# A change to a kernel

A Trainium2 kernel in raw Bass. Each change is traced through the code before it is run; then its result is given, and at the end why.

## The inputs

From the reference program:

~~~python
kernel_name = 'mk_prb_d2_jaxref_r8_79cd21'
~~~

The reference program's inputs, by name, type and shape:

~~~text
L0_attn_hidden_states: float32 [4, 1024, 128]
L0_attn_Wq: float32 [128, 1024]
L0_attn_bq: float32 [1024]
L0_attn_Wk: float32 [128, 1024]
L0_attn_bk: float32 [1024]
L0_attn_Wv: float32 [128, 1024]
L0_attn_bv: float32 [1024]
L0_attn_Wb: float32 [128, 16]
L0_attn_bb: float32 [16]
L0_attn_Wfd: float32 [128, 16]
L0_attn_bfd: float32 [16]
L0_attn_fast_decay_bias: float32 [16]
L0_attn_Wsd: float32 [128, 16]
L0_attn_bsd: float32 [16]
L0_attn_slow_decay_bias: float32 [16]
L0_attn_Wfg: float32 [128, 16]
L0_attn_bfg: float32 [16]
L0_attn_Wsg: float32 [128, 16]
L0_attn_bsg: float32 [16]
L0_attn_Wg: float32 [128, 1024]
L0_attn_bg: float32 [1024]
L0_attn_onorm_w: float32 [64]
L0_attn_Wo: float32 [1024, 128]
L0_attn_bo: float32 [128]
L0_attn_resonance_flux: float32 []
L0_ffn_w_gate: float32 [352, 128]
L0_ffn_w_up: float32 [352, 128]
L0_ffn_w_down: float32 [128, 352]
L1_attn_y: float32 [2, 256, 128]
L1_attn_Wq: float32 [128, 128]
L1_attn_Wk: float32 [128, 128]
L1_attn_Wv: float32 [128, 128]
L1_attn_Wp: float32 [128, 128]
L1_attn_bp: float32 [128]
L1_ffn_Wg: float32 [128, 8]
L1_ffn_bg: float32 [8]
L1_ffn_W1: float32 [8, 128, 512]
L1_ffn_b1: float32 [8, 512]
L1_ffn_W2: float32 [8, 512, 128]
L1_ffn_b2: float32 [8, 128]
~~~

## The kernel

This version passes the check below. Parts that the changes do not touch are left out, as marked.

~~~python
from contextlib import ExitStack
import concourse.bass as bass
import numpy as np
from concourse import mybir
F32 = mybir.dt.float32
BF16 = mybir.dt.bfloat16
ALU = mybir.AluOpType
ACT = mybir.ActivationFunctionType
AX = mybir.AxisListType.X
ds = bass.ds
P = 128
D = 128
B, L = 4, 1024
T = B * L // P
H0, DK = 16, 64
HD = H0 * DK
INNER = 352
BLOCK = 16
# ... lines 19 to 33 left out
TIES_DOWN = 1.0 - 2.0 ** -22
class Count:
    def __init__(self, eng, sem, per=0):
        self.eng, self.sem, self.per, self.base, self.n = eng, sem, per, 0, 0
# ... lines 38 to 42 left out
    def link(self, ins):
        self.done(ins)
        self.eng.wait_ge(self.sem, self.base + self.n)
    def end(self):
        assert self.n == self.per, (self.n, self.per)
def layer_kernel(nc, a, out):
    ctx = ExitStack()
    with ctx:
# ... lines 51 to 71 left out
        qk_s = nc.dram_tensor("qk_s", (2, 3, P, B * L), BF16, kind="Internal").ap()
        banks = ctx.enter_context(nc.psum_tensor("banks", [P, 8 * 512], F32))
        bank = [banks[:, 512 * n:512 * n + 512] for n in range(8)]
# ... lines 75 to 92 left out
        fc = sb("fc", [P, T * D], scope=s1)
        xn = sb("xn", [P, T, D], scope=s1)
        xq = sb("xq", [P, T, D], scope=s1)
        fa = sb("fa", [P, T * D], scope=s1)
        above_fa = sb("above_fa", [P, T * D], scope=s1)
        fsc = sb("fsc", [P, 2, T * D // BLOCK], scope=s1)
        NW = 6 * P + INNER
        wraw = sb("wraw", [P, NW], scope=s1)
        wqt = sb("wqt", [P, NW], scope=s1)
# ... lines 102 to 104 left out
        silu_g = sb("silu_g", [P, 2, INNER], scope=s1)
        hid = sb("hid", [P, 2, INNER], scope=s1)
        hq = sb("hq", [P, 2, INNER], scope=s1)
        hqT = sb("hqT", [P, 2, 3, P], scope=s1)
        fc_top = fc[:, T * D - NW:T * D]
# ... lines 110 to 193 left out
        S = sb("S", [P, DK, DK], scope=s3)
# ... lines 195 to 254 left out
        earlier = sb("earlier", [P, P], scope=sP)
# ... lines 256 to 292 left out
        wq_done = sem("wq_done")
        wt_done = sem("wt_done")
        wT_done = sem("wT_done")
        xq_done = sem("xq_done")
# ... lines 297 to 302 left out
        hsign_done = sem("hsign_done")
        v_ffn = sem("v_ffn")
        hq_done = sem("hq_done")
        h_turned = sem("h_turned")
        hT_done = sem("hT_done")
        down_done = sem("down_done")
        ffn_added = sem("ffn_added")
# ... lines 310 to 312 left out
        p_sq_q = ffn_added
# ... lines 314 to 320 left out
        p_stored = [sem(f"p_stored{n}") for n in range(2)] + [hq_done, h_turned]
        res_out, res_in = hT_done, down_done
        prj_sems = p_stored[2:4] + [res_out, res_in, ffn_added]
# ... lines 324 to 428 left out
        ln_sems = [hsign_done, wq_done, wt_done, wT_done, xq_done, ld, ld1, sign_done, v_ffn]
# ... lines 430 to 439 left out
        def end_phase(eng):
            phases[eng] = phases.get(eng, 0) + 5
            eng.drain().then_inc(phase, 1)
            eng.wait_ge(phase, phases[eng])
        def tile(buf, i):
            return buf[:, i, :] if isinstance(i, int) else buf[:, ds(i, 1), :].rearrange("p a d -> p (a d)")
        def layernorm(dve, c, src, dst, turned, layer):
            tot, mean, rstd = stats[:, 0, :], stats[:, 1, :], stats[:, 2, :]
            c.link(dve.tensor_reduce(tot, src[:, :, :], AX, ALU.add))
            c.link(dve.tensor_scalar(mean, tot, 1.0 / D, None, ALU.mult))
            c.link(dve.tensor_tensor(dst[:, :, :], src[:, :, :], mean.unsqueeze(2).to_broadcast([P, T, D]), ALU.subtract))
            sq = turned[:, :].rearrange("p (t d) -> p t d", d=D)
            c.link(dve.tensor_tensor(sq, dst[:, :, :], dst[:, :, :], ALU.mult))
            c.link(dve.tensor_reduce(tot, sq, AX, ALU.add))
            dve.tensor_scalar(mean, tot, 1.0 / D, LN_EPS, ALU.mult, ALU.add).then_inc(var_done, 1)
            dve.wait_ge(std_done, layer + 1)
            c.link(dve.reciprocal(rstd, tot))
            c.link(dve.tensor_tensor(dst[:, :, :], dst[:, :, :], rstd.unsqueeze(2).to_broadcast([P, T, D]), ALU.mult))
        FP = T // 2
        gate2, up2 = (banks[:, 512 * n:512 * n + 1024].rearrange("p (y w) -> p y w", y=2)[:, :, 0:INNER] for n in (1, 3))
        down2 = banks[:, 512 * 6:512 * 8].rearrange("p (y w) -> p y w", y=2)[:, :, 0:D]
        turn2 = banks[:, 512 * 6:512 * 8].rearrange("p (y w) -> p y w", y=2)[:, :, P:4 * P]
        STEPS1 = B * H1 // 2
        A_UNITS = [(t, c) for t in range(TB) for c in ((1, 0) if t >= 4 else (0,))]
        B_UNITS = [(j, c) for j in range(TB) for c in ((0, 1) if j < 4 else (1,))]
        UNITS, LAG = len(A_UNITS), 3
        def schedule(s):
            for k in range(UNITS):
                if k == 2:
                    yield "m", s - 1, 0
                if k == 3:
                    yield "t", s - 3, 0
                yield "a", s, k
                if k < LAG:
                    yield "b", s - 2, UNITS - LAG + k
                else:
                    yield "b", s - 1, k - LAG
                if k >= UNITS - TB:
                    yield "v", s - 2, k - (UNITS - TB)
        program = [x for s in range(STEPS1 + 3) for x in schedule(s) if 0 <= x[1] < STEPS1]
        ring = [x for x in program if x[0] in "amb"]
        place = {x: n for n, x in enumerate(ring)}
        def slot(x):
            return place[x] % 3
        def slot_of(x):
            return banks[:, 1024 * slot(x):1024 * slot(x) + 1024].rearrange("p (e w) -> p e w", e=2)
        def wait_slot(eng, x):
            if place[x] >= 3:
                kind, s, k = ring[place[x] - 3]
                if kind == "a":
                    eng.wait_ge(a_read, UNITS * s + k + 1)
                elif kind == "m":
                    eng.wait_ge(m_read, s + 1)
                else:
                    eng.wait_ge(b_read, UNITS * s + k + 1)
        def a_width(k):
            t, c = A_UNITS[k]
            return min(512, (t + 1) * P - 512 * c)
        def b_span(k):
            j, c = B_UNITS[k]
# ... lines 500 to 521 stand in the diff
        tb = inv_mem[:, PT * SUB * SUB:2 * PT * SUB * SUB].rearrange("p (t n) -> p t n", t=PT)
        tt = inv_mem[:, 2 * PT * SUB * SUB:3 * PT * SUB * SUB].rearrange("p (t n) -> p t n", t=PT)
        iprod = inv_mem[:, 3 * PT * SUB * SUB:3 * PT * SUB * SUB + PT * (SUB - 1) * (SUB - 1)]
        PART_AT = 2
        INVERSE = ((1, 2, 3), (4, 5, 6), (7, 8), (9,), (10,), (11,), (12,), (13,), (14,), (15,))
        GROUPS = 4 * T
        MASKS, ZERO_AT = 9, 22
        TILE_IN = 16 * (6 + 3 * NB)
        def first(k):
            return k // 4 % TB == 0
        def later(k):
            return sum(not first(j) for j in range(k + 1))
        def heads(k):
            g = k % 4
            return [(m, 4 * g + m, slice(64 * (m % 2), 64 * (m % 2) + 64), m // 2) for m in range(4)]
        def inverse_of(k, lv):
            if lv == 0:
                return xc0[:, k // 4 % 2, 4 * (k % 4):4 * (k % 4) + 4, :]
            return (xc1, xc2, tw)[lv - 1][:, k % 2, :, :]
        def slot4(k):
            return bank[4 * (k % 2):4 * (k % 2) + 4]
        HALVES = (slice(0, 64), slice(64, 128))
        def quarters(lv):
            return [(0, HALVES[0], HALVES[1])] if lv == LEVELS - 1 else [(b, HALVES[b], HALVES[b]) for b in range(2)]
        def products(k, lv, b):
            at = (0, 0, 256)[lv]
            return slot4(k)[3 - b if lv == 0 else b][:, at:at + 4 * (SUB << lv)]
        def updates(k, lv, b):
            at = (64, 128, 0)[lv]
            return slot4(k)[3 - b if lv == 0 else b][:, at:at + 4 * (SUB << lv)]
        def span4(k, first_bank, banks_):
            at = 512 * (4 * (k % 2) + first_bank)
            return banks[:, at:at + 512 * banks_]
        def chunk_sync(sp):
            pj = proj_s.rearrange("(t p) n -> t p n", p=P)
            def load_part(c):
                for n in range(2):
                    sp.wait_ge(nblk_out[n], 16 * (PT // 2) * (c + 1))
                for j in range(NB):
                    q, part_ = j // 2, slice(SUB * (j % 2), SUB * (j % 2) + SUB)
                    for t in range(PT):
                        sp.dma_start(nb[j:P:NB, t, :].rearrange("h (s o) -> h s o", o=SUB), nblk_s[PT * c + t, q, part_, :, part_].rearrange("s h o -> h s o")).then_inc(nb_in, 16)
            def store_part(c):
                sp.wait_ge(inv_set, 2 * c + 2)
                for kind, src in ((0, tb), (1, tt)):
                    sp.dma_start(blk_s[PT * c:PT * c + PT, kind, :, :, :, :].rearrange("t h j s o -> (h j) t (s o)"), src).then_inc(inv_out, 16)
# ... lines 568 to 591 left out
            for e in range(2):
                for k, src in enumerate((gates_s[H0 + e:2 * H0:2, :], gates_s[2 * H0 + e:3 * H0:2, :], vnorm_s[e:H0:2, :])):
                    for b in range(B):
                        sp.dma_start(bd[64 * e:64 * e + 64, k, b, :], src[:, b * L:b * L + L].rearrange("h (c o) -> h c o", c=TB)).then_inc(bd_in, 16)
# ... lines 596 to 624 left out
            for e in range(2):
                for k, src in enumerate((gam[:, 0], gam[:, 1], cend[:, 0], cend[:, 1])):
                    sp.dma_start(cf_s[e, k].rearrange("g j t o -> (g j) (t o)"), src[64 * e:64 * e + 64].rearrange("p t o -> p (t o)")).then_inc(gate_out, 16)
# ... lines 628 to 668 left out
        def chunk_pool(pool):
# ... lines 670 to 703 left out
            def bound_step(t):
# ... lines 705 to 707 left out
                bs.link(pool.tensor_tensor(bt[:, :, :, :], old, bd[:, 0:2, :, t].unsqueeze(2).to_broadcast([P, 2, 3, B]), ALU.mult))
                bs.link(pool.tensor_tensor(bt[:, :, 2, :], bt[:, :, 2, :], bd[:, 2, :, t].unsqueeze(1).to_broadcast([P, 2, B]), ALU.add))
# ... lines 710 to 733 left out
            def scale_values(k):
# ... lines 735 to 738 left out
                pool.tensor_tensor(nycv[:, k % 2, :, P:2 * P].rearrange("p h (m v) -> p h m v", m=2),
                                  cf[:, i % 2, 32:64].rearrange("p (m h) -> p h m", m=2)[:, 4 * g:4 * g + 4, :].unsqueeze(3).to_broadcast([P, 4, 2, DK]),
                                  qkv_t[:, i % 2, 2 * HD + 256 * g:2 * HD + 256 * g + 256].rearrange("p (h v) -> p h v", v=DK).unsqueeze(2).to_broadcast([P, 4, 2, DK]),
# ... lines 742 to 1035 left out
        def chunk_dve(dve, seq):
# ... lines 1037 to 1040 left out
            for t in range(SUB):
                w = 2 + t
                src, dst = cc[:, t % 2], cc[:, (t + 1) % 2]
                fd_, sd_ = (gu[:, k, :, t].unsqueeze(2).to_broadcast([P, T, w]) for k in range(2))
                fg_, sg_ = (gu[:, k, :, t].unsqueeze(2).to_broadcast([P, T, w + 1]) for k in (2, 3))
                seq.link(dve.tensor_tensor(ca[:, 0, :, 0:w], src[:, 0, :, 0:w], fd_, ALU.mult))
                seq.link(dve.tensor_tensor(ca[:, 1, :, 0:w], src[:, 1, :, 0:w], sd_, ALU.mult))
                seq.link(dve.scalar_tensor_tensor(out=dst[:, 0, :, 0:w], in0=ca[:, 1, :, 0:w], scalar=rf_c[:, 0:1], in1=ca[:, 0, :, 0:w], op0=ALU.mult, op1=ALU.add))
                seq.link(dve.scalar_tensor_tensor(out=dst[:, 1, :, 0:w], in0=ca[:, 0, :, 0:w], scalar=rf_c[:, 0:1], in1=ca[:, 1, :, 0:w], op0=ALU.mult, op1=ALU.add))
                seq.link(dve.tensor_copy(dst[:, :, :, w], one_rf[:, 0:1].unsqueeze(2).to_broadcast([P, 2, T])))
                seq.link(dve.tensor_tensor(ca[:, 0, :, 0:w + 1], dst[:, 0, :, 0:w + 1], fg_, ALU.mult))
                seq.link(dve.tensor_tensor(ca[:, 1, :, 0:w + 1], dst[:, 1, :, 0:w + 1], sg_, ALU.mult))
# ... lines 1053 to 1059 left out
            def inverse_row(c, s_):
# ... lines 1061 to 1063 left out
                seq.link(dve.tensor_tensor(pr, lower_[:, :, s_, 0:s_].unsqueeze(2).to_broadcast(sh), rows[:, :, 0:s_, 0:s_].rearrange("p t j k -> p t k j"), ALU.mult))
# ... lines 1065 to 1086 left out
            for j in range(NB):
                for m in range(2):
# ... lines 1089 to 1094 left out
                    seq.link(dve.tensor_tensor(ca[:, 0, :, 0:SUB], prev[0], pv[:, j, :, 2 * m].unsqueeze(2).to_broadcast(wide), ALU.mult))
                    seq.link(dve.tensor_tensor(ca[:, 1, :, 0:SUB], prev[1], pv[:, j, :, 2 * m + 1].unsqueeze(2).to_broadcast(wide), ALU.mult))
# ... lines 1097 to 1111 left out
            seq.link(dve.tensor_tensor(own, pq[:, 0:NB - 1, :, :].rearrange("p j t q -> p j (t q)"), bmask[:, 1:NB].unsqueeze(2).to_broadcast([P, NB - 1, 4 * T]), ALU.mult))
            seq.link(dve.tensor_reduce(flat, own.rearrange("p j n -> p n j"), AX, ALU.add))
            seq.link(dve.tensor_scalar(yp[:, :, 0:4:3], yp[:, :, 0:4:3], bmask[:, 0:1], None, ALU.add))
            for m in range(2):
                seq.link(dve.tensor_tensor(ca[:, 0, :, 0:SUB], glc[:, :, 0, :], yp[:, :, m].unsqueeze(2).to_broadcast(wide), ALU.mult))
                seq.link(dve.tensor_tensor(ca[:, 1, :, 0:SUB], glc[:, :, 1, :], yp[:, :, 2 + m].unsqueeze(2).to_broadcast(wide), ALU.mult))
# ... lines 1118 to 1123 left out
            def keep_scores(k):
# ... lines 1125 to 1128 left out
                dve.tensor_tensor(stk[:, k % 2, :, 0:P].rearrange("p (k e) t -> p e k t", e=2),
                                  span4(k, 0, 2).rearrange("p (e k w t) -> p e k w t", e=2, w=2, t=P)[:, :, :, 1, :],
                                  umask[:, :].unsqueeze(1).unsqueeze(1).to_broadcast([P, 2, 2, P]), ALU.mult).then_inc(st_set, 1)
# ... lines 1132 to 1140 left out
            def keep_update(k, lv):
# ... lines 1142 to 1150 left out
                for out_, rows, right in quarters(lv):
# ... lines 1152 to 1154 left out
                    else:
                        last = dve.scalar_tensor_tensor(out=inverse_of(k, lv + 1)[right, :, 0:w], in0=inverse_of(k, lv)[right, :, :], scalar=halves[right, lv, 0:1],
                                                        in1=new_, op0=ALU.mult, op1=ALU.subtract)
# ... lines 1158 to 1176 left out
            def new_state(k, step):
# ... lines 1178 to 1181 left out
                if step == 0:
                    dve.wait_ge(z_mm, k + 1)
                if k == 0 and step == 0:
                    dve.wait_ge(pc_in, 32)
                if i % TB == TB - 1:
                    if step == 2:
# ... lines 1188 to 1193 left out
                if step == 0:
                    ch.link(dve.tensor_tensor(zs[:, :, :], st, zz, ALU.add))
                if step < 2:
                    ch.link(dve.tensor_tensor(za[:, step], zv[:, :, step:step + 1, :].to_broadcast(sh), pcv[:, :, :, step:step + 1].to_broadcast(sh), ALU.mult))
# ... lines 1198 to 1202 left out
            def put_output(k, step):
# ... lines 1204 to 1207 left out
                if step == 0:
# ... lines 1209 to 1211 left out
                for e in (0, 1) if step == 0 else ():
                    oq = bk[2 + e][:, 256:512].rearrange("p (h m v) -> p h m v", m=2, v=DK)
                    gm_ = cf[:, n, 0:32].rearrange("p (m h) -> p h m", m=2)[:, 4 * g + e:4 * g + 4:2, :].unsqueeze(3).to_broadcast([P, 2, 2, DK])
                    ch.link(dve.tensor_tensor(oa[:, e:4:2, :, :], oq, gm_, ALU.mult))
                if step == 0:
# ... lines 1217 to 1220 left out
            def check_bound():
# ... lines 1222 to 1226 left out
                for j in range(2):
                    seq.link(dve.tensor_tensor(bh[:, j], cols3[:, :, j, :], bnx[:, :, j].unsqueeze(1).to_broadcast(wide4), ALU.mult))
# ... lines 1229 to 1274 left out
        def capped(eng):
            eng.wait_ge(flag_set, 1)
            flag = eng.value_load(capped_flag[0:1, 0:1], min_val=0, max_val=1)
            return eng.If(flag > 0)
        @block.sync
        def _(sp):
# ... lines 1281 to 1284 left out
            for m, w in enumerate(("w_gate", "w_up")):
                for c in range(3):
                    rows = min(P, INNER - P * c)
                    sp.dma_start(wraw[0:rows, (3 * m + c) * P:(3 * m + c + 1) * P],
                                 a[w][P * c:P * c + rows, :]).then_inc(ld1, 16)
            sp.dma_start(wraw[:, 6 * P:NW], a["w_down"]).then_inc(ld1, 16)
# ... lines 1291 to 1325 left out
            with capped(sp):
                sp.dma_start(rf_col[:, :], a["rf"].partition_broadcast(P)).then_inc(ld3, 16)
                for j in range(2):
                    for b in range(B):
                        p0 = j * B * H0 + b * H0
                        for buf, kind in ((gdec, 1 + j), (gout, 3 + j)):
                            sp.dma_start(buf[p0:p0 + H0, :], gates_s[kind * H0:kind * H0 + H0, b * L:b * L + L]).then_inc(ld3, 16)
# ... lines 1333 to 1351 left out
            for dst, src in ((wq1, a["W1q"]), (wk1, a["W1k"])):
                sp.dma_start(dst[:, :].rearrange("p (h d) -> p h d", d=D1), src.rearrange("p r (e c) -> p (r e) c", e=2)[:, :, 0:D1]).then_inc(ld5, 16)
# ... lines 1354 to 1369 left out
            sp.dma_start(xs_s.rearrange("(t p) d -> p t d", p=P), zero_t[:, :].unsqueeze(1).to_broadcast([P, NT, D])).then_inc(zero_out, 16)
# ... lines 1371 to 1376 left out
            def load_pairs(r, some=range(12)):
# ... lines 1378 to 1380 left out
                for e in range(2):
                    for m in range(6):
                        if 6 * e + m not in some:
                            continue
                        rows = slice(64 * e + D1 * m, 64 * e + D1 * m + D1)
                        for z, level, dst in ((0, of_q[m], q_parts[rows, n, :, :]), (1, of_k[m], k_parts[rows, n, :, :])):
                            src = qk_s[z, level, :, b * L:b * L + L].rearrange("(h d) t -> d h t", d=D1)
                            h = 4 * (r % 4) + e
                            sp.dma_start(dst, src[:, h:h + 3:2, :]).then_inc(qk_in[n], 16)
            sp.wait_ge(xs_out, 16 * T)
            for j in range(NT + 6):
                if j < NT and j % 2 == 0:
                    if j >= 8:
                        sp.wait_ge(xt_mm, j - 6)
                    w = min(2, NT - j)
                    sp.dma_start(xst[:, j // 2 % 4, 0:w, :], xs_t[j:j + w].rearrange("a p d -> p a d")).then_inc(xs_in[j // 2 % 4], 16)
                if j >= 6:
                    sp.wait_ge(y_set, j - 5)
                    sp.dma_start(ys_t[j - 6], ysb[:, (j - 6) % 4, :]).then_inc(y_out[(j - 6) % 4], 16)
                if j == 8:
                    for n in range(4):
                        sp.wait_ge(parts_out[n], 96)
                    sp.wait_ge(qk_init, 10)
                if 8 <= j < 20:
                    load_pairs(0, [j - 8])
            load_pairs(1)
            for r in range(2, STEPS1 // 2):
                load_pairs(r)
            ov = out.rearrange("(t p) d -> p t d", p=P)
            for i in range(T // 4):
                sp.wait_ge(pr_added, i + 1)
                sp.dma_start(ov[:, 4 * i:4 * i + 4, :], res[:, 4 * i:4 * i + 4, :]).then_inc(out_stored, 16)
            sp.wait_ge(out_stored, 16 * (T // 4))
        @block.gpsimd
        def _(pool):
            pool.memset(wraw[:, :], 0.0).then_inc(const_set, 1)
            pool.memset(ident[:, :], 0.0).then_inc(const_set, 1)
            pool.memset(ones_row[:, :], 1.0).then_inc(const_set, 1)
            pool.wait_ge(const_set, 3)
            pool.affine_select(out=ident[:, :], in_=ident[:, :], compare_op=ALU.not_equal, fill=1.0, base=0,
                               pattern=[[-1, P]], channel_multiplier=1).then_inc(const_set, 1)
            pool.memset(ones3[:, :], 1.0).then_inc(bias_set, 1)
            pool.wait_ge(xq_done, 1)
            pool.memset(bias3[:, :], 0.0).then_inc(bias_set, 1)
            pool.wait_ge(ld2, 144)
            split = Count(pool, bias_split)
            split.link(pool.tensor_copy(bias_h[:, 0, :], bias_p[:, :]))
            split.link(pool.tensor_tensor(bias_r[:, 0, :], bias_p[:, :], bias_h[:, 0, :], ALU.subtract))
# ... lines 1429 to 1434 stand in the diff
            for i in range(T + 1):
                if i >= 1:
                    pool.wait_ge(v_prj, i + 1)
                    pool.tensor_tensor(prj_f[:, i - 1, H0:2 * H0], prj_f[:, i - 1, H0:2 * H0], sb_tok[:, i - 1, :], ALU.mult).then_inc(p_sq, 1)
                if i < T:
                    pool.wait_ge(p_silu, 8 * i + 6)
                    if i:
                        pool.wait_ge(p_red, 3 * i)
                    x = prj[:, i % 4, 2 * HD:3 * HD]
                    pool.tensor_tensor(prj_sq[:, 2, :], x, x, ALU.mult).then_inc(p_sq, 1)
            pool.wait_ge(p_silu, 8 * T)
            pool.memset(gl[:, 0:3 * T // 4, :, :], 0.0).then_inc(cc_set, 1)
            pool.wait_ge(p_red, 3 * T)
            pool.memset(gl[:, 3 * T // 4:T, :, :], 0.0).then_inc(cc_set, 1)
            end_phase(pool)
            chunk_pool(pool)
            with capped(pool):
                pool.memset(mix[:, :], 0.0).then_inc(swap_set, 1)
                for n, off in enumerate((64, -64)):
                    pool.wait_ge(swap_set, n + 1)
                    pool.affine_select(out=mix[:, :], in_=mix[:, :], compare_op=ALU.not_equal, fill=1.0, base=off,
                                       pattern=[[-1, P]], channel_multiplier=1).then_inc(swap_set, 1)
                mv = mem_s.rearrange("(b t) (h d) -> b h t d", b=B, h=H0)
                with pool.Fori(0, L // (2 * STEPS)) as i:
                    for n in range(2):
                        pool.wait_ge(stepped[n], i + 1)
                        for b in range(B):
                            pool.dma_start(mv[b, :, ds(i * (2 * STEPS) + n * STEPS, STEPS), :], obuf[b * H0:b * H0 + H0, n, :, :])\
                                .then_inc(o_stored[n], 16)
                for n in range(2):
                    pool.wait_ge(o_stored[n], L // (2 * STEPS) * 64)
            end_phase(pool)
            for x in again:
                pool.sem_clear(x).then_inc(cleared, 1)
            pool.wait_ge(cleared, len(prj_sems) + len(again))
            pool.drain()
            for i in range(T):
                pool.wait_ge(om_in[i % 3], 32 * (i // 3 + 1))
                if i >= 2:
                    pool.wait_ge(og_set, i - 1)
                pool.tensor_tensor(gated[:, i % 2, :], om[:, i % 3, 0, :], om[:, i % 3, 1, :], ALU.mult).then_inc(o_gated, 1)
                if 4 <= i < 8:
                    pool.memset(q_parts[:, i % 2, i // 2 % 2, :], 0.0).then_inc(qk_init, 1)
                elif 8 <= i < 12:
                    pool.memset(k_parts[:, i % 2, i // 2 % 2, :], 0.0).then_inc(qk_init, 1)
                elif 12 <= i < 14:
# ... lines 1481 to 1502 left out
            for s in range(STEPS1):
                for j in range(TB):
                    pool.wait_ge(b_read, UNITS * s + B_UNITS.index((j, j // 4)) + 1)
                    diagonal = probs[:, s % 2, :, prob_at(j):prob_at(j) + P]
                    pool.affine_select(out=diagonal, in_=diagonal, compare_op=ALU.is_ge, fill=0.0, base=0,
                                       pattern=[[0, 2], [1, P]], channel_multiplier=-1).then_inc(diag_cut, 1)
                for t in range(4 * s, min(4 * s + 4, T)):
                    pool.indirect_dma_start(xnT1[:, P * t:P * t + P], None, ys_s[:, :], bass.IndirectOffsetOnAxis(ap=pos_i[:, t:t + 1], axis=0)).then_inc(g_in, 16)
        @block.tensor
        def _(pe):
            pe.wait_ge(const_set, 4)
            pe.wait_ge(wq_done, 1)
            for n in range(6):
                pe.transpose(bank[n // 3][:, P * (n % 3):P * (n % 3 + 1)], wqt[:, P * n:P * (n + 1)], ident[:, :])
            for c in range(3):
                w = min(P, INNER - P * c)
                last = pe.transpose(bank[2][0:w, P * c:P * (c + 1)], wqt[:, 6 * P + P * c:6 * P + P * c + w], ident[:, :])
            last.then_inc(wt_done, 1)
            pe.wait_ge(wT_done, 3)
            def turn_x(p):
                if p == 0:
                    pe.wait_ge(xq_done, 1)
                pe.wait_ge(xT_done, 2 * p)
                for y in range(2):
                    pe.transpose(bank[0][:, P * y:P * y + P], xn[:, 2 * p + y, :], ident[:, :])
                for y in range(2):
                    last = pe.transpose(bank[0][:, 2 * P + P * y:3 * P + P * y], xq[:, 2 * p + y, :], ident[:, :])
                last.then_inc(x_turned, 1)
            def gate_up(p):
                pe.wait_ge(xT_done, 2 * p + 2)
                if p:
                    pe.wait_ge(hid_done, p)
                for n in range(2):
                    for y in range(2):
                        last = pe.matmul(bank[1 + y + 2 * n][:, 0:INNER], xqT[:, y, :], wguT[:, n, 0:INNER], start=True, stop=True)
                    last.then_inc(gu_done, 1)
            def gate_logits(p):
                if p == 0:
                    pe.wait_ge(ld2, 144)
                else:
                    pe.wait_ge(g_raw, 2 * p)
                pe.matmul(bank[5][0:5 * H0, 0:2 * P], wgate[:, :], xnT[:, 2 * P * p:2 * P * p + 2 * P], start=True, stop=True)
                for y in range(2):
                    at = 2 * P + H0 * y
                    last = pe.matmul(bank[5][:, at:at + H0], xnT[:, 2 * P * p + P * y:2 * P * p + P * y + P], wgate[:, 0:H0], start=True, stop=True)
                last.then_inc(g_mm, 1)
# ... lines 1549 to 1554 stand in the diff
                        last = pe.transpose(bank[6 + y][0:w, P + P * c:2 * P + P * c], hq[:, y, P * c:P * c + w], ident[:, :])
# ... lines 1556 to 1562 stand in the diff
                        last = pe.matmul(bank[6 + y][:, 0:D], hqT[0:w, y, c, :], wdT[0:w, c, :], start=(c == 0), stop=(c == 2))
                last.then_inc(down_done, 1)
            turn_x(0)
            gate_up(0)
            turn_x(1)
            gate_logits(0)
            for p in range(FP + 1):
                if p >= 1:
                    turn_hidden(p - 1)
                if p + 1 < FP:
                    gate_up(p + 1)
                if p >= 1:
                    down(p - 1)
                if p + 2 < FP:
                    turn_x(p + 2)
                if p + 1 < FP:
                    gate_logits(p + 1)
            end_phase(pe)
            pe.wait_ge(bias_in, 16)
            for i in range(T):
                for n in range(8):
                    if i:
                        pe.wait_ge(p_silu, 8 * (i - 1) + n + 1)
                    pe.matmul(bank[n], xnT[:, P * i:P * i + P], wproj[:, 512 * n:512 * n + 512], start=True, stop=False)
                    pe.matmul(bank[n], ones3[:, :], bias3[:, 512 * n:512 * n + 512], start=False, stop=True).then_inc(p_mm, 1)
            pe.wait_ge(p_var, 2)
            for t in range(T):
                if t % 4 == 0:
                    pe.wait_ge(p_silu, 8 * (T - 1) + t // 4 + 1)
                if t == T - 4:
                    pe.wait_ge(p_var, 4)
                last = pe.transpose(bank[t // 4][0:H0, P * (t % 4):P * (t % 4) + P], vv[:, t, :], ident[:, :])
                if t % 4 == 3:
                    last.then_inc(vv_turned, 1)
            end_phase(pe)
            chunk_pe(pe)
            with capped(pe):
                pe.wait_ge(r_ready, 1)
                with pe.Fori(0, L // (2 * STEPS)) as i:
                    for s in range(2 * STEPS):
                        pe.wait_ge(updated, 2 * STEPS * i + s + 1)
                        for n in range(8):
                            last = pe.matmul(bank[n], mix[:, :], Snew[:, 512 * n:512 * n + 512], start=True, stop=True)
                        last.then_inc(mixed, 1)
                        if s % STEPS == STEPS - 1:
                            n = s // STEPS
# ... lines 1609 to 1779 left out
        def _(act):
# ... lines 1781 to 1787 left out
            act.copy(wdT[0:INNER - 2 * P, 2, :], bank[2][0:INNER - 2 * P, 2 * P:3 * P]).then_inc(wT_done, 1)
# ... lines 1789 to 1797 left out
            def keep_hidden(p):
                act.wait_ge(h_turned, p + 1)
                act.wait_ge(down_done, p)
                act.copy(hqT[:, :, 0:2, :], turn2[:, :, 0:2 * P].rearrange("p y (c w) -> p y c w", c=2)).then_inc(hT_done, 1)
                act.copy(hqT[0:INNER - 2 * P, :, 2, :], turn2[0:INNER - 2 * P, :, 2 * P:3 * P]).then_inc(hT_done, 1)
# ... lines 1803 to 1810 left out
            for p in range(FP + 1):
                if p >= 1:
                    keep_hidden(p - 1)
                if p + 1 < FP:
                    gate(p + 1)
                if p + 2 < FP:
                    keep_x(p + 2)
                if p + 1 < FP:
                    keep_logits(p + 1)
                if p == FP - 2:
                    act.wait_ge(g_raw, 2 * FP)
# ... lines 1822 to 1853 left out
            with capped(act):
                with act.Fori(0, L // (2 * STEPS)) as i:
                    for s in range(2 * STEPS):
# ... lines 1857 to 1862 left out
                        act.activation(S[:, :, :].rearrange("p k v -> p (k v)"), banks[:, :], ACT.Copy, scale=cap[:, 5:6]).then_inc(state_set, 1)
            end_phase(act)
            for i in range(T + 7):
# ... lines 1866 to 1870 left out
                if 1 <= i <= T:
                    j = i - 1
                    act.wait_ge(o_var, j + 1)
                    act.activation(orn[:, j % 2, :], orn[:, j % 2, :], ACT.Sqrt, bias=on_eps[:, 0:1], scale=1.0 / DK).then_inc(o_std, 1)
# ... lines 1875 to 1917 left out
                        act.wait_ge(parts_out[y % 4], 48)
                    act.copy(parts[:, y % 4, 0, :], banks[:, 1024 * (y % 4):1024 * (y % 4) + 1024]).then_inc(hi_set, 1)
                if y:
                    act.wait_ge(rest_set, y)
                    act.copy(parts[:, (y - 1) % 4, 1, :], rest[:, (y - 1) % 2, :]).then_inc(mid_set, 1)
            def turn_slots(j):
                act.wait_ge(xt_mm, j + 1)
                if j >= 2:
                    act.wait_ge(h_mm, j - 1)
                act.copy(xsT[:, j % 2, :], bank[j % 2][:, 0:P]).then_inc(xt_set, 1)
            for n in range(4):
                act.wait_ge(parts_out[n], 96)
            turn_slots(0)
            for k in range(NT):
                if k + 1 < NT:
                    turn_slots(k + 1)
                if k >= 2:
                    act.wait_ge(e_mm, k - 1)
                act.wait_ge(h_mm, k + 1)
                for c in range(4):
                    act.activation(hT1[:, k % 2, c, :], bank[2 + k % 2][:, P * c:P * c + P], ACT.Silu, bias=wt[:, k % 3, 2 * HID + c:2 * HID + c + 1]).then_inc(h_silu, 1)
            for n in range(4):
                act.wait_ge(y_out[n], 16 * len(range(n, NT, 4)))
            for kind, s, k in program:
                if kind == "b":
                    if k == 0 and s >= 2:
                        act.wait_ge(av2_mm, s - 1)
                    first, end = b_span(k)
                    j = B_UNITS[k][0]
                    at, w = prob_at(j) + first - P * j, end - first
                    act.wait_ge(b_mm, UNITS * s + k + 1)
                    act.activation(probs[:, s % 2, :, at:at + w], slot_of((kind, s, k))[:, :, 0:w], ACT.Exp, scale=D1 ** -0.5).then_inc(b_read, 1)
                elif kind == "m" and s >= 2:
                    keep_values(s - 2)
            for s in range(STEPS1 - 2, STEPS1):
                keep_values(s)
            for g in range(T // 4):
                act.wait_ge(o1_turned, g + 1)
                if g >= 2:
                    act.wait_ge(pr_mm, g - 1)
                act.copy(oT1[:, g % 2, :], bank[g % 2]).then_inc(o1T_set, 1)
        @block.vector
        def _(dve):
            seq = Count(dve, v_seq)
            dve.wait_ge(ld, 64)
# ... lines 1963 to 1972 stand in the diff
                dve.wait_ge(silu_done, p + 1)
                dve.wait_ge(gu_done, 2 * p + 2)
                dve.tensor_tensor(hid[:, :, :], silu_g[:, :, :], up2, ALU.mult).then_inc(hid_done, 1)
            def add_down(p):
                dve.wait_ge(down_done, p + 1)
                dve.tensor_tensor(res[:, 2 * p:2 * p + 2, :], res[:, 2 * p:2 * p + 2, :], down2, ALU.add).then_inc(ffn_added, 1)
# ... lines 1979 to 1991 stand in the diff
                    dve.wait_ge(g_raw, 2 * FP)
                    dve.tensor_tensor(sb_tok[:, :, :], sb_tok[:, :, :], beta_row[:, 0:2 * H0:2].unsqueeze(1).to_broadcast([P, T, H0]), ALU.add).then_inc(b_summed, 1)
                    dve.wait_ge(ld2, 144)
                    dve.tensor_tensor(bgate[:, 2:3], bgate[:, 0:1], bgate[:, 1:2], ALU.add).then_inc(g_bias, 1)
            add_down(FP - 1)
            end_phase(dve)
            for lv in range(LEVELS):
                q = P // (2 * SUB << lv)
                seq.link(dve.tensor_reduce(half4[:, :, 0:q], ident[:, :].rearrange("p (q a t) -> p a q t", q=q, a=2), AX, ALU.add))
                seq.link(dve.tensor_reduce(halves[:, lv, :], half4[:, :, 0:q], AX, ALU.add))
            seq.link(dve.tensor_reduce(bmask[:, :], ident[:, :].rearrange("p (h j) -> p j h", j=NB), AX, ALU.add))
            dve.wait_ge(ld2, 144)
            dve.scalar_tensor_tensor(out=rf_abs[:, :], in0=rf_c[:, :], scalar=-1.0, in1=rf_c[:, :], op0=ALU.mult, op1=ALU.max).then_inc(rf_set, 1)
            seq.link(dve.tensor_scalar(one_rf[:, :], rf_c[:, :], 1.0, None, ALU.add))
            dve.memset(prj_eps[:, :], 1e-6).then_inc(bias_set, 1)
            dve.wait_ge(bias_set, 3)
            dve.wait_ge(sb_root, 1)
            prc = Count(dve, v_prj)
            dve.wait_ge(cleared, len(prj_sems))
            prc.link(dve.tensor_copy(prj_f[:, :, 2 * H0:3 * H0], sb_tok[:, :, :]))
            pv_ = Count(dve, p_var)
            for i in range(T + 1):
                if i == T - 2:
                    dve.wait_ge(p_red, 3 * (T - 4))
                    for _ in range(2):
                        pv_.link(dve.tensor_tensor(vv[:, 0:T - 4, :], vv[:, 0:T - 4, :], sb_tok[:, 0:T - 4, :], ALU.mult))
                if i >= 1:
                    dve.wait_ge(p_std, i)
                    prc.link(dve.reciprocal(prj_f[:, i - 1, 0:2 * H0], prj_n[:, (i - 1) % 2, 1, :]))
                if i < T:
                    dve.wait_ge(p_sq_q, 2 * i + 1)
                    dve.tensor_reduce(prj_n[:, i % 2, 0, 0:H0], prj_sq[:, 0, :].rearrange("p (h d) -> p h d", d=DK), AX, ALU.add).then_inc(p_red, 1)
                if i >= 1:
                    t = i - 1
                    dve.wait_ge(p_sq, 2 * i)
                    qkv3 = prj[:, t % 4, 0:3 * HD].rearrange("p (h d) -> p h d", d=DK)
                    dve.tensor_tensor(qkv3, qkv3, prj_f[:, t, :].unsqueeze(2).to_broadcast([P, 3 * H0, DK]), ALU.mult).then_inc(p_normed, 1)
                if i < T:
                    for w, dst in ((1, prj_n[:, i % 2, 0, H0:2 * H0]), (2, vv[:, i, :])):
                        if w == 1:
                            dve.wait_ge(p_sq_q, 2 * i + 2)
                        else:
                            dve.wait_ge(p_sq, 2 * i + 1)
                        dve.tensor_reduce(dst, prj_sq[:, w, :].rearrange("p (h d) -> p h d", d=DK), AX, ALU.add).then_inc(p_red, 1)
            dve.wait_ge(p_red, 3 * T)
# ... lines 2037 to 2040 left out
            with capped(dve):
# ... lines 2042 to 2051 left out
                with dve.Fori(0, L // (2 * STEPS)) as i:
# ... lines 2053 to 2055 left out
                    for s in range(2 * STEPS):
# ... lines 2057 to 2064 left out
                        rec.link(dve.tensor_tensor(prod[:, :, :], S[:, :, :], k_.unsqueeze(2).to_broadcast([P, DK, DK]), ALU.mult))
                        rec.link(dve.tensor_reduce(small[:, 0, :], prod[:, :, :].rearrange("p k v -> p v k"), AX, ALU.add))
                        rec.link(dve.scalar_tensor_tensor(out=small[:, 1, :], in0=small[:, 0, :], scalar=gcur[:, 1, s:s + 1], in1=v_, op0=ALU.mult, op1=ALU.add))
                        rec.link(dve.tensor_tensor(outer[:, :, :], k_.unsqueeze(2).to_broadcast([P, DK, DK]),
                                                   small[:, 1, :].unsqueeze(1).to_broadcast([P, DK, DK]), ALU.mult))
# ... lines 2070 to 2079 left out
                        rec.link(dve.tensor_tensor(prod[:, :, :], S[:, :, :], q_.unsqueeze(2).to_broadcast([P, DK, DK]), ALU.mult))
# ... lines 2081 to 2092 left out
            oc.link(dve.tensor_tensor(res[:, :, :], res[:, :, :], bout.unsqueeze(1).to_broadcast([P, T, D]), ALU.add))
            for i in range(T + 3):
# ... lines 2095 to 2100 left out
                if 1 <= i <= T:
# ... lines 2102 to 2107 left out
                    dve.tensor_tensor(og[:, y, :].rearrange("p (h d) -> p h d", d=DK), gated[:, y, :].rearrange("p (h d) -> p h d", d=DK),
                                      orn[:, y, :].unsqueeze(2).to_broadcast([P, H0, DK]), ALU.mult).then_inc(og_set, 1)
# ... lines 2110 to 2120 left out
            for g in range(T // 4):
                four = xn1[:, 4 * g:4 * g + 4, :]
                dve.tensor_tensor(four, four, stats[:, 2, 4 * g:4 * g + 4].unsqueeze(2).to_broadcast([P, 4, D]), ALU.mult).then_inc(norm_done, 1)
            dve.wait_ge(mask_set, 10)
            dve.wait_ge(ld6, 48)
            for g in range(T // 4):
# ... lines 2127 to 2130 left out
                dve.tensor_tensor(logit[:, 4 * g:4 * g + 4, :], v_ps[:, :, D:D + E1], bg1[:, :].unsqueeze(1).to_broadcast([P, 4, E1]), ALU.add).then_inc(v_set, 1)
# ... lines 2132 to 2136 left out
            dve.tensor_tensor(rt[:, 0, :, :], logit[:, :, :], top.unsqueeze(2).to_broadcast(wide), ALU.subtract).then_inc(r_ready1, 1)
# ... lines 2138 to 2141 left out
            seq.link(dve.tensor_tensor(share, share, rs[:, 0, :].unsqueeze(2).to_broadcast(wide), ALU.mult))
            seq.link(dve.tensor_reduce(top_w[:, :], share, AX, ALU.max))
            best, cand = rt[:, 0, :, :], rt[:, 2, :, :]
            numbers = number[:, 0:E1].unsqueeze(1).to_broadcast(wide)
            seq.link(dve.tensor_tensor(best, share, top_w[:, :].unsqueeze(2).to_broadcast(wide), ALU.is_ge))
            seq.link(dve.scalar_tensor_tensor(out=cand, in0=numbers, scalar=-float(E1), in1=best, op0=ALU.add, op1=ALU.mult))
            seq.link(dve.tensor_reduce(rs[:, 1, :], cand, AX, ALU.min))
            dve.scalar_tensor_tensor(out=best, in0=numbers, scalar=-float(E1), in1=rs[:, 1, :].unsqueeze(2).to_broadcast(wide),
# ... lines 2150 to 2155 left out
            for step in (1, 2, 4, 8, 16):
                seq.link(dve.tensor_tensor(scan[:, 1 - y, PAD:PAD + T, :], scan[:, y, PAD:PAD + T, :], scan[:, y, PAD - step:PAD - step + T, :], ALU.add))
# ... lines 2158 to 2161 left out
            seq.link(dve.tensor_tensor(by_e, count.unsqueeze(2).to_broadcast([P, E1, T]), times_p[:, :].unsqueeze(1).to_broadcast([P, E1, T]), ALU.is_gt))
# ... lines 2163 to 2165 left out
            for step in (1, 2, 4):
                seq.link(dve.tensor_tensor(escan[:, 1 - y, EP:EP + E1], escan[:, y, EP:EP + E1], escan[:, y, EP - step:EP - step + E1], ALU.add))
# ... lines 2168 to 2171 left out
            seq.link(dve.tensor_tensor(rank[:, :, :], rank[:, :, :], start_e[:, :].unsqueeze(1).to_broadcast(wide), ALU.add))
# ... lines 2173 to 2175 left out
            seq.link(dve.tensor_tensor(full[:, :, :], end_e.unsqueeze(1).to_broadcast([P, NT, E1]), number[:, :].unsqueeze(2).to_broadcast([P, NT, E1]), ALU.is_le))
# ... lines 2177 to 2179 left out
            for y in range(2 * B):
# ... lines 2181 to 2183 left out
                dve.tensor_tensor(rest[:, y % 2, :], banks[:, 1024 * (y % 4):1024 * (y % 4) + 1024], parts[:, y % 4, 0, :], ALU.subtract).then_inc(rest_set, 1)
                dve.wait_ge(mid_set, y + 1)
                dve.tensor_tensor(parts[:, y % 4, 2, :], rest[:, y % 2, :], parts[:, y % 4, 1, :], ALU.subtract).then_inc(lo_set, 1)
# ... lines 2187 to 2199 left out
            seq.link(dve.tensor_tensor(res[:, :, :], res[:, :, :], bp1[:, :].unsqueeze(1).to_broadcast([P, T, D]), ALU.add))
# ... lines 2201 to 2214 left out
            def split_maxima(s):
# ... lines 2216 to 2223 left out
                onc.link(dve.tensor_tensor(mx_rest[:, :, :], top, at[0], ALU.subtract))
                onc.link(dve.tensor_copy(at[1], mx_rest[:, :, :]))
                dve.tensor_tensor(at[2], mx_rest[:, :, :], at[1], ALU.subtract).then_inc(max_split, 1)
            for kind, s, k in program:
# ... lines 2228 to 2233 left out
                elif kind == "m":
# ... lines 2235 to 2237 left out
                    dve.tensor_tensor(q_less[:, s % 2, :], q_parts[:, (s // 2) % 2, s % 2, :], slot_of((kind, s, k)).rearrange("p e w -> p (e w)"), ALU.subtract).then_inc(m_read, 1)
                elif kind == "t":
# ... lines 2240 to 2243 left out
                    dve.tensor_tensor(o_all[:, b * TB:b * TB + TB, 2 * D1 * p:2 * D1 * p + 2 * D1].rearrange("p t (e d) -> p t e d", d=D1), o_ps[:, :, :, 0:D1],
                                      inv_o[:, :, :].unsqueeze(3).to_broadcast([P, TB, 2, D1]), ALU.mult).then_inc(o_norm, 1)
# ... lines 2246 to 2304 left out
~~~

## The check

Each version is built for the chip and then run in the instruction-level simulator with its race detector on. The run must end, and the outputs must be finite and agree with the reference within bounds. A version can fail by a data race, a semaphore race, a deadlock, NaN or inf, wrong values, a read of memory that it has not written, or a refusal by the build. The simulator fills memory that was never written with NaN and refuses most reads of bytes that still belong to an earlier tile.

## Change 1, to the kernel above

~~~diff
--- before.py
+++ after.py
@@ -500,22 +500,28 @@
             return max(P * j, 512 * c), 512 * c + 512
         def prob_at(j):
             return sum(TB - x for x in range(j)) * P
-        def quantize(dve, c, src, n, y, step, sc, dst, before_last):
+        def round_blocks(dve, c, src, n, y, step, sc):
             def blocks(x):
                 return x.rearrange("p (n k) -> p n k", k=BLOCK)
-            def spread(x):
-                return x.unsqueeze(2).to_broadcast([P, n, BLOCK])
             scale, inv = sc[:, 0, 0:n], sc[:, 1, 0:n]
             c.link(dve.tensor_reduce(scale, blocks(src), AX, ALU.max, apply_absolute_value=True))
             c.link(dve.tensor_scalar(scale, scale, 1.0 / 6.0, 1e-12, ALU.mult, ALU.max))
             c.link(dve.reciprocal(inv, scale))
-            c.link(dve.scalar_tensor_tensor(out=blocks(y), in0=blocks(src), scalar=TIES_DOWN, in1=spread(inv), op0=ALU.mult, op1=ALU.mult))
+            c.link(dve.scalar_tensor_tensor(out=blocks(y), in0=blocks(src), scalar=TIES_DOWN, in1=inv.unsqueeze(2).to_broadcast([P, n, BLOCK]), op0=ALU.mult, op1=ALU.mult))
             c.link(dve.tensor_scalar(step.bitcast(I32), y.bitcast(I32), EXPONENT, None, ALU.bitwise_and))
             c.link(dve.tensor_scalar(step, step, 1.0, ROUNDER, ALU.max, ALU.mult))
             c.link(dve.tensor_tensor(y, y, step, ALU.add))
-            c.link(dve.tensor_tensor(y, y, step, ALU.subtract))
-            before_last()
-            return dve.tensor_tensor(blocks(dst), blocks(y), spread(scale), ALU.mult)
+            return dve.tensor_tensor(y, y, step, ALU.subtract)
+        def scaled(eng, y, n, sc, dst):
+            def blocks(x):
+                return x.rearrange("p (n k) -> p n k", k=BLOCK)
+            return eng.tensor_tensor(blocks(dst), blocks(y), sc[:, 0, 0:n].unsqueeze(2).to_broadcast([P, n, BLOCK]), ALU.mult)
+        PAIR = 2 * INNER
+        NPB = PAIR // BLOCK
+        def pair_of(buf, p):
+            return buf[:, PAIR * (p % 2):PAIR * (p % 2) + PAIR]
+        def scales_of(p):
+            return fsc[:, :, NPB * (p % 2):NPB * (p % 2) + NPB]
         PT = T // 8
         inv_mem = res[:, :, :].rearrange("p t d -> p (t d)")
         nb = inv_mem[:, 0:PT * SUB * SUB].rearrange("p (t n) -> p t n", t=PT)
@@ -1429,6 +1435,10 @@
             split.link(pool.tensor_copy(bias_h[:, 1, :], bias_r[:, 0, :]))
             split.link(pool.tensor_tensor(bias_r[:, 1, :], bias_r[:, 0, :], bias_h[:, 1, :], ALU.subtract))
             split.done(pool.tensor_copy(bias_h[:, 2, :], bias_r[:, 1, :]))
+            for p in range(FP):
+                pool.wait_ge(hsign_done, p + 1)
+                pool.wait_ge(h_turned, p)
+                scaled(pool, pair_of(fa, p), NPB, scales_of(p), hq[:, :, :].rearrange("p y w -> p (y w)")).then_inc(hq_done, 1)
             end_phase(pool)
             for x in prj_sems:
                 pool.sem_clear(x).then_inc(cleared, 1)
@@ -1549,6 +1559,7 @@
             def turn_hidden(p):
                 pe.wait_ge(hq_done, p + 1)
                 pe.wait_ge(hT_done, 2 * p)
+                pe.wait_ge(ffn_added, p)
                 for y in range(2):
                     for c in range(3):
                         w = min(P, INNER - P * c)
@@ -1556,7 +1567,6 @@
                 last.then_inc(h_turned, 1)
             def down(p):
                 pe.wait_ge(hT_done, 2 * p + 2)
-                pe.wait_ge(ffn_added, p)
                 for y in range(2):
                     for c in range(3):
                         w = min(P, INNER - P * c)
@@ -1963,10 +1973,12 @@
             layernorm(dve, seq, res, xn, xnT, 0)
             dve.tensor_copy(stats[:, 3, 0:1], stats[:, 2, 0:1]).then_inc(norm_done, 1)
             xf = xn[:, :, :].rearrange("p t d -> p (t d)")
-            quantize(dve, seq, xf, T * D // BLOCK, fa[:, :], fc[:, :], fsc, xq[:, :, :].rearrange("p t d -> p (t d)"), lambda: None).then_inc(xq_done, 1)
+            seq.link(round_blocks(dve, seq, xf, T * D // BLOCK, fa[:, :], fc[:, :], fsc))
+            scaled(dve, fa[:, :], T * D // BLOCK, fsc, xq[:, :, :].rearrange("p t d -> p (t d)")).then_inc(xq_done, 1)
             dve.wait_ge(ld1, 112)
             dve.wait_ge(xq_done, 1)
-            quantize(dve, seq, wraw[:, :], NW // BLOCK, fa[:, 0:NW], fc_top, fsc, wqt[:, :], lambda: None).then_inc(wq_done, 1)
+            seq.link(round_blocks(dve, seq, wraw[:, :], NW // BLOCK, fa[:, 0:NW], fc_top, fsc))
+            scaled(dve, fa[:, 0:NW], NW // BLOCK, fsc, wqt[:, :]).then_inc(wq_done, 1)
             dve.wait_ge(wq_done, 1)
             ffn = Count(dve, v_ffn)
             def hidden(p):
@@ -1979,13 +1991,11 @@
             hidden(0)
             for p in range(FP):
                 dve.wait_ge(hid_done, p + 1)
-                dve.wait_ge(hq_done, p)
-                def before_last():
-                    if p:
-                        add_down(p - 1)
-                    dve.wait_ge(h_turned, p)
-                quantize(dve, ffn, hid[:, :, :].rearrange("p y w -> p (y w)"), 2 * INNER // BLOCK, fa[:, 0:2 * INNER], fc_top[:, 0:2 * INNER],
-                         fsc, hq[:, :, :].rearrange("p y w -> p (y w)"), before_last).then_inc(hq_done, 1)
+                if p >= 2:
+                    dve.wait_ge(hq_done, p - 1)
+                round_blocks(dve, ffn, hid[:, :, :].rearrange("p y w -> p (y w)"), NPB, pair_of(fa, p), fc_top[:, 0:PAIR], scales_of(p)).then_inc(hsign_done, 1)
+                if p:
+                    add_down(p - 1)
                 if p + 1 < FP:
                     hidden(p + 1)
                 if p == FP - 2:
~~~

### Trace

1. Hunks in order.
- `quantize` becomes `round_blocks` (ends with an unlinked subtract it returns) and `scaled(eng, ...)`. New names: `PAIR` = 704, `NPB` = 44, `pair_of`, `scales_of`.
- gpsimd gets a loop of FP = 16 trips: waits `hsign_done`, `h_turned`; reads `fa`, `fsc`; writes `hq`; increments `hq_done`.
- `turn_hidden` gains `pe.wait_ge(ffn_added, p)`, and `down` loses it (banks 6, 7).
- vector: the xq and wqt calls are split.
- vector: the hidden loop drops the final multiply and its `before_last`. It waits `hq_done` p-1 from p = 2, increments `hsign_done`, then runs `add_down(p - 1)`.

2. Shapes. T = 32 and D = 128, so `fa` has 4096 columns. `pair_of` covers 0:704 or 704:1408. `fsc` is [P, 2, 256]; `scales_of` takes columns 0:44 or 44:88, and `sc[:, 0, 0:n]` with n = 44 fits. 704 / 16 = 44, so `blocks` divides evenly. `hq` is [P, 2, 352], and flattening gives 704. Both branches stay in bounds.

3. Is the Pool operation legal? `scaled(pool, ...)` is a tensor_tensor multiply with SBUF operands and a step-0 last dimension on in1. `scale_values` and `bound_step` in this kernel use the same form on Pool. No PSUM operand appears, which is what the Trainium skill's PSUM page requires of GpSimd.

4. The xq and wqt path. The subtract is wrapped by `seq.link(round_blocks(...))`, so it completes before `scaled(dve, ...)` reads `fa`. The number of `seq` increments is as before. `dve.wait_ge(xq_done, 1)` stands before `fa` and `fsc` are rewritten, and `dve.wait_ge(wq_done, 1)` before the hidden loop. Arithmetic and operand order are the same. Closed.

5. First trips on Vector and Pool.
- p = 0: DVE waits `hid_done` 1, writes `fa[0:704]` and scales 0:44, and the subtract raises `hsign_done` to 1. Pool waits for 1 and `h_turned` 0, then writes `hq`; `hq_done` = 1. The scale was written by an operation whose `ffn.link` wait preceded the subtract, so that increment covers it.
- p = 1: DVE writes `fa[704:1408]` and scales 44:88, which Pool's trip 0 does not touch. Pool waits `h_turned` 1 before overwriting `hq`, so PE's reads for pair 0 are over.
- p = 2: DVE returns to the first half after `dve.wait_ge(hq_done, p - 1)` = 1, that is Pool's trip 0 complete.
- p = 15: waits `hq_done` 14, Pool's trip 13, same half. The distance is right for two halves.

6. Is `fc_top` safe with a single copy? Subtract p reads it and is not linked. The next writer is the bitwise_and of p + 1. Between them DVE waits `hid_done` p+2, raised by a later DVE instruction, and then two or more `ffn.link` waits. The skill's PSUM page gives the Vector queue as strict FIFO, and these waits are on completions of instructions behind the subtract. Only DVE touches `fc_top` in the printed FFN loop. `hid` is last read by the linked scalar_tensor_tensor, before `hidden(p + 1)` writes it.

7. Banks 6 and 7. Formerly `hq_done` p+1 implied that `add_down(p - 1)` was done, because `before_last` ran it first. That implication has gone. Can PE turn pair p while DVE reads `down2`, a collision on the same bank and quadrant? `turn_hidden(p)` now has `pe.wait_ge(ffn_added, p)`, raised by `add_down(p - 1)`. For p = 1 it needs 1, from `add_down(0)`. `down(p)` comes later on the same queue, so its dropped wait is covered. ACT's `keep_hidden(p)` waits `h_turned` p+1, hence also follows `add_down(p - 1)`; `down(p)` waits `hT_done` 2p+2, after ACT's reads. `add_down(p)` waits `down_done` p+1. The three engines take turns.

8. Can the waits close a cycle? Take iteration p = 1.
- DVE's `add_down(0)` needs `down_done` 1. PE runs `turn_hidden(0)` (needs `hq_done` 1, `ffn_added` 0), `gate_up(2)` (needs `xT_done` 6 from `keep_x(2)` and `hid_done` 2, which DVE gave at the end of iteration 0), then `down(0)` (needs `hT_done` 2).
- ACT's `keep_hidden(0)` needs only `h_turned` 1 and `down_done` 0.

Then `turn_hidden(1)` needs `hq_done` 2 (`hsign_done` 2, raised before `add_down(0)`; `h_turned` 1) and `ffn_added` 1, which follows `down(0)`. No circle.

9. Middle and end. For p = 14, DVE waits `g_raw` 32. That needs `gate_logits(15)` in PE trip 14, after `turn_hidden(13)` (`hq_done` 14, `ffn_added` 13), `gate_up(15)` (`hid_done` 15) and `down(13)`. DVE gave `hsign_done` 14 and `add_down(12)` in iteration 13 and `hid_done` 15 at its end. PE's trip 16 needs `hq_done` 16 and `ffn_added` 15, both from DVE iteration 15 and Pool trip 15. `down(15)` feeds the final `add_down(FP - 1)`.

10. Does Pool reach its loop? It waits `xq_done` 1 and `ld2` 144 first, then its own bias splits. PE already waits `ld2` 144 in `gate_logits(0)`, before `turn_hidden(0)`. The lines that issue `ld2` are left out, but that wait does not depend on PE's later work.

11. Semaphore reuse. `hq_done`, now raised by Pool, belongs to `prj_sems`. Pool clears them after `end_phase(pool)`, which drains and waits for all five engines, so every increment and wait is past. `hsign_done` now ends at 16. It sits in `ln_sems` beside `wq_done` and `ld`, which also end nonzero, so the reuse there must handle a nonzero value. The contents of `again` and any other alias are left out. `ffn` makes one increment fewer per pair, and each link computes its target from its own count.

12. Aliasing of `fa`. After the weights, the earlier code stayed inside `fa[:, 0:1120]`; columns 1120:1408 are newly used late in the phase. Pool's `bias3` memset behind `xq_done` shows that some memory is freed at that point. Allocation lines and the later loads are left out, so no overlap can be shown.

13. Weighing. No printed line leaves an access unordered, a cycle or a changed value. The riskiest visible access is PE's transpose into banks 6 and 7 against DVE's `down2` read, closed by the moved `pe.wait_ge(ffn_added, p)`. The half reuse of `fa` is closed by `dve.wait_ge(hq_done, p - 1)`. The remaining doubt is the unseen layout above `fa` column 1120 and unseen uses of `hsign_done`. The version is expected to pass.

Verdict before the run: it passes the check (chance of passing: 77 in 100).

### Result

The version passed the check. It also gave the right result on a Trainium2 chip.

## Why change 1 passed

A near version failed with a data race:

~~~text
PsumBankConflict: PSUM bank conflict (core 0): DVE READ(banks) and the earlier PE WRITE(banks) both use PSUM bank 6, partitions 0-31, and nothing orders them: the earlier instruction is PE instruction #61 and engine DVE is only synchronized with PE instructions through #51.
Prior Instruction I-8473 :  PE Matmult out=[dt.float32@banks_set+3456:[[4096, 96], [1, 128]]] in=[dt.float32@ident_set:[[128, 128], [1, 128]], dt.float32@hq_set+256:[[704, 128], [1, 96]]] start_tensor_calc=True stop_tensor_calc=True is_transpose=True tile_size=(128, 128) tile_position=(0, 0) 
[cut]
~~~

From that version to this one:

~~~diff
--- before.py
+++ after.py
@@ -1560,4 +1560,5 @@
                 pe.wait_ge(hq_done, p + 1)
                 pe.wait_ge(hT_done, 2 * p)
+                pe.wait_ge(ffn_added, p)
                 for y in range(2):
                     for c in range(3):
@@ -1567,5 +1568,4 @@
             def down(p):
                 pe.wait_ge(hT_done, 2 * p + 2)
-                pe.wait_ge(ffn_added, p)
                 for y in range(2):
                     for c in range(3):
~~~

The easiest place to break was banks 6 and 7. DVE's `add_down(p - 1)` reads `down2` there, and PE's `turn_hidden(p)` transposes `hq` into the same banks. Before the change, `before_last` ran `add_down(p - 1)` ahead of the multiply that raised `hq_done`, so `hq_done` p+1 implied that the read was over. Now Pool raises `hq_done` after waiting only `hsign_done` and `h_turned`, and `hsign_done` is raised before `add_down(p - 1)`. The line that restores the order is `pe.wait_ge(ffn_added, p)` in `turn_hidden`. `down(p)` stays covered: `turn_hidden(p)` is issued earlier on the PE queue, and its wait has already been met.

The near version kept that wait in `down`, after the transposes. Its message names PE instruction #61 with `is_transpose=True`, input `hq_set+256`, 96 rows out, at offset 3456 = 6·512 + 384. That is `turn_hidden` with y = 0, c = 2, in bank 6. The DVE side is named only as READ(banks), likely `down2` in `add_down`. Those columns, 0:D, are disjoint from column 384 on. The deciding rule comes from the message and the Trainium skill's PSUM page alike: two engines collide by bank and quadrant, whatever the columns. The near version on a chip: not run.

The trace in hindsight. The forecast was right. Step 7 decided it: it saw that `hq_done` no longer implied `add_down(p - 1)` and closed this with the moved wait. Steps 8 and 9 recount correctly: `gate_up(2)` needs `hid_done` 2, and trip 14 needs `hid_done` 15, both given one DVE iteration earlier. The 1120 columns, the 704 and 1408 bounds and the one fewer `ffn` increment (8 to 7) also hold. One supporting remark in step 3 is loose: `scale_values` has its step-0 last dimension on in0, and the step-0 dimension of `bound_step` is not the last, so neither is exactly the form of `scaled`; both do show Pool tensor_tensor multiplies with broadcast operands, and the pass bears out the conclusion. Steps 10, 11 and 12 rested partly on left-out lines: who issues `ld2`, how `hsign_done` is reused, and what lies above `fa` column 1120. The simulator pass settles these doubts for the checker, and the chip run gave the right result.

To carry over. When part of a step moves to another engine, list what its old semaphore increment implied about neighbouring work in program order. For PSUM, check that each write into a bank waits for the other engine's reads of that bank, even at other columns.
